# A change to a kernel

A Trainium2 kernel in raw Bass. Each change is traced through the code before it is run; then its result is given, and at the end why.

## The inputs

From the reference program:

~~~python
kernel_name = 'mk_decoder_preln_d2_seqx_r8_0bd736'
~~~

The reference program's inputs, by name, type and shape:

~~~text
x: float32 [16, 256, 128]
ctx_512: float32 [16, 64, 64]
L0_attn_in_proj_w: float32 [512, 128]
L0_attn_conv_w: float32 [256, 1, 4]
L0_attn_conv_b: float32 [256]
L0_attn_x_proj_w: float32 [40, 256]
L0_attn_dt_proj_w: float32 [256, 8]
L0_attn_dt_proj_b: float32 [256]
L0_attn_A_log: float32 [256, 16]
L0_attn_D: float32 [256]
L0_attn_out_proj_w: float32 [128, 256]
L0_attn_gate_w: float32 [8, 128]
L0_attn_w1: float32 [8, 512, 128]
L0_attn_w2: float32 [8, 128, 512]
L0_xattn_Wk: float32 [128, 128]
L0_xattn_bk: float32 [128]
L0_xattn_Wq: float32 [128, 128]
L0_xattn_bq: float32 [128]
L0_xattn_Wv: float32 [128, 128]
L0_xattn_bv: float32 [128]
L0_xattn_Wck: float32 [64, 128]
L0_xattn_bck: float32 [128]
L0_xattn_Wcq: float32 [128, 128]
L0_xattn_bcq: float32 [128]
L0_xattn_Wcv: float32 [64, 128]
L0_xattn_bcv: float32 [128]
L0_xattn_Wp: float32 [128, 128]
L0_xattn_bp: float32 [128]
L0_ffn_clip_x: float32 [1]
L0_ffn_clip_down: float32 [1]
L0_ffn_w_gate: float32 [352, 128]
L0_ffn_w_up: float32 [352, 128]
L0_ffn_w_down: float32 [128, 352]
L1_attn_w_in: float32 [128, 128]
L1_attn_w_out: float32 [128, 128]
L1_attn_w_gate: float32 [128, 128]
L1_attn_b_gate: float32 [128]
L1_attn_log_decay: float32 [64]
L1_attn_frequency: float32 [64]
L1_attn_coupling: float32 [4, 16, 16]
L1_attn_w_mlp1: float32 [512, 128]
L1_attn_b_mlp1: float32 [512]
L1_attn_w_mlp2: float32 [128, 512]
L1_attn_b_mlp2: float32 [128]
L1_attn_ln1_g: float32 [128]
L1_attn_ln1_b: float32 [128]
L1_attn_ln2_g: float32 [128]
L1_attn_ln2_b: float32 [128]
L1_xattn_ln1_g: float32 [128]
L1_xattn_ln1_b: float32 [128]
L1_xattn_ln2_g: float32 [128]
L1_xattn_ln2_b: float32 [128]
L1_xattn_a1_wq: float32 [16, 128, 32]
L1_xattn_a1_wk: float32 [16, 128, 32]
L1_xattn_a1_wv: float32 [16, 128, 32]
L1_xattn_a1_li1_w: float32 [512, 128]
L1_xattn_a1_li1_b: float32 [128]
L1_xattn_a1_lnx_g: float32 [128]
L1_xattn_a1_lnx_b: float32 [128]
L1_xattn_a1_lny_g: float32 [128]
L1_xattn_a1_lny_b: float32 [128]
L1_xattn_a1_ln3_g: float32 [128]
L1_xattn_a1_ln3_b: float32 [128]
L1_xattn_a1_li2_w: float32 [128, 512]
L1_xattn_a1_li2_b: float32 [512]
L1_xattn_a1_li3_w: float32 [512, 128]
L1_xattn_a1_li3_b: float32 [128]
L1_xattn_a2_wq: float32 [16, 128, 32]
L1_xattn_a2_wk: float32 [16, 64, 32]
L1_xattn_a2_wv: float32 [16, 64, 32]
L1_xattn_a2_li1_w: float32 [512, 128]
L1_xattn_a2_li1_b: float32 [128]
L1_xattn_a2_lnx_g: float32 [128]
L1_xattn_a2_lnx_b: float32 [128]
L1_xattn_a2_lny_g: float32 [64]
L1_xattn_a2_lny_b: float32 [64]
L1_xattn_a2_ln3_g: float32 [128]
L1_xattn_a2_ln3_b: float32 [128]
L1_xattn_a2_li2_w: float32 [128, 512]
L1_xattn_a2_li2_b: float32 [512]
L1_xattn_a2_li3_w: float32 [512, 128]
L1_xattn_a2_li3_b: float32 [128]
L1_ffn_Wr: float32 [8, 128]
L1_ffn_W1: float32 [8, 512, 128]
L1_ffn_W2: float32 [8, 128, 256]
~~~

## The kernel

This version passes the check below. Parts that the changes do not touch are left out, as marked.

~~~python
import itertools
import math
from contextlib import ExitStack
import concourse.bass as bass
from concourse import mybir
F32 = mybir.dt.float32
BF16 = mybir.dt.bfloat16
I32 = mybir.dt.int32
U32 = mybir.dt.uint32
ACT = mybir.ActivationFunctionType
ALU = mybir.AluOpType
AX_X = mybir.AxisListType.X
P = 128
NB, L = 16, 256
NT = NB * L // P
# ... lines 16 to 33 left out
class Steps:
# ... lines 35 to 38 left out
    def begin(self, turn):
        if isinstance(turn, int):
            if self.origin is None:
# ... lines 42 to 46 left out
        else:
            if self.origin is None:
# ... lines 49 to 165 left out
def mamba(nc, xres, rt, ident, dram, mtag, store):
# ... lines 167 to 170 left out
    E, T = 8, 8
    LUMPS = NT // T
# ... lines 173 to 177 left out
    with ExitStack() as ctx:
# ... lines 179 to 229 left out
        before = sc.sb("before", [P, P])
# ... lines 231 to 233 left out
        both = sc.sb("both", [P, T, E])
# ... lines 235 to 260 left out
        names = ("weights", "zeroed", "selected", "setup", "step", "h_ready", "xn_ready", "rr_ready", "turned",
# ... lines 262 to 265 left out
                 "consts", "rturned", "rowT_ready", "logits", "lgs_ready", "doubled", "chosen", "split", "shared", "ranked", "slotted",
                 "run_ready", "counted", "route_step")
        S = {n: sc.sem(n) for n in names}
# ... lines 269 to 283 left out
        def routed(t):
            return (t - 6) // 4 if isinstance(t, int) and t in (6, 10, 14) else None
# ... lines 286 to 296 left out
        def _(pool):
# ... lines 298 to 306 left out
                pool.wait_ge(S["means"], 2 if isinstance(t, int) and t == 0 else 4)
                wait(pool, S["xn_ready"], t)
                nc.gpsimd.tensor_tensor(norm.rstd[:], rows(var, t), norm.power[:], ALU.pow).then_inc(norm.rstd_ready, 1)
                pool.wait_ge(norm.rstd_ready, t + 1)
                rstd = norm.rstd[:, :, 0]
                nc.gpsimd.tensor_tensor(shift[:], cols(nmean, t), rstd, ALU.mult).then_inc(S["shifts"], 1)
                st.do(nc.gpsimd.tensor_tensor(ss[:], rows(stat, t)[:, :, 7], rstd, ALU.mult))
                st.do(nc.gpsimd.tensor_tensor(ss[:], ss[:], rstd, ALU.mult))
                st.done(nc.gpsimd.tensor_tensor(rr[:], ss[:], norm.power[:, :, 0], ALU.pow))
                st.hold(spare)
                nc.gpsimd.tensor_scalar(rr[:], rr[:], 1e12 * math.sqrt(C), None, ALU.min).then_inc(S["rr_ready"], 1)
            def split(t, s):
                pool.wait_ge(S["bc_copied"], t + 1)
                pool.wait_ge(S["high_ready"], t + 1)
                wait(pool, S["bc_ready"], (t - 1) * SP)
                st.done(nc.gpsimd.tensor_tensor(bcr[:], bc[:], bc3[s][0:32, :], ALU.subtract))
                st.hold(spare)
                st.done(nc.gpsimd.tensor_copy(bc3[s][32:64, :], bcr[:]))
                st.hold(spare)
                st.do(nc.gpsimd.tensor_copy(bcm[:], bcr[:]))
                nc.gpsimd.tensor_tensor(bc3[s][64:96, :], bcr[:], bcm[:], ALU.subtract).then_inc(S["bc3_ready"], 1)
                pool.wait_ge(S["bc3_ready"], t + 1)
                st.hold(spare)
            def lost_part(t):
                pool.wait_ge(S["kept_part"], 2 * t + 2)
                st.do(nc.gpsimd.tensor_tensor(lost[:], em[:], part[:], ALU.subtract))
                pool.wait_ge(S["mag_ready"], 4 * t + 4)
                nc.gpsimd.tensor_tensor(pos[:], pos[:], lost[:], ALU.add).then_inc(S["pos_ready"], 1)
            def grow(t):
                pool.wait_ge(S["h_ready"], t + 1)
                nc.gpsimd.tensor_tensor(rows(xres, t), rows(xres, t), h[:], ALU.add).then_inc(S["grown"], 1)
            def steps_in(t, s):
                pool.wait_ge(S["lg_ready"], t + 1)
                pool.wait_ge(S["pos_ready"], t + 1)
                wait(pool, S["decayed"], 2 * t)
                nc.gpsimd.tensor_tensor(delta[:], pos[:], lg[:], ALU.add).then_inc(S["delta_ready"], 1)
                pool.wait_ge(S["delta_ready"], t + 1)
                wait(pool, S["bc_used"], (t - 1) * SP + NG)
                nc.gpsimd.tensor_tensor(du[:], delta[:], u[s][:], ALU.mult).then_inc(S["du_ready"], 1)
            def root_out(t):
                pool.wait_ge(S["oss_ready"], t + 1)
                wait(pool, S["x2_ready"], t)
                st.done(nc.gpsimd.tensor_tensor(orr[:], oss[:], norm.power[:, :, 0], ALU.pow))
                st.hold(spare)
                nc.gpsimd.tensor_scalar(orr[:], orr[:], 1e12, math.sqrt(C), ALU.min, ALU.mult).then_inc(S["orr_ready"], 1)
            front(0)
            grow(0)
            split(0, 0)
            lost_part(0)
            steps_in(0, 0)
            exact = dict(allow_small_or_imprecise_dtypes=True)
            pool.iota(col[:], pattern=[[0, T], [1, E]], base=0, channel_multiplier=0, **exact).then_inc(S["consts"], 1)
            pool.iota(first12[:, :, C], pattern=[[1, NT]], base=0, channel_multiplier=NT, **exact).then_inc(S["consts"], 1)
            pool.iota(turn_w[:], pattern=[[0, E], [XW, CAP // XW]], base=0, channel_multiplier=0, **exact).then_inc(S["consts"], 1)
            pool.iota(tile_no[:], pattern=[[1, J], [0, E]], base=0, channel_multiplier=0, **exact).then_inc(S["consts"], 1)
            pool.memset(ones[:], 1.0).then_inc(S["consts"], 1)
            pool.memset(run[:], 0.0).then_inc(S["consts"], 1)
            pool.memset(before[:], 0.0).then_inc(S["consts"], 1)
            pool.wait_ge(S["consts"], 7)
            pool.affine_select(out=before[:], in_=before[:], compare_op=ALU.is_ge, fill=1.0, base=0,
                               pattern=[[-1, P]], channel_multiplier=1).then_inc(S["consts"], 1)
            pool.wait_ge(S["consts"], 8)
            pool.wait_ge(filled, 32 * BLANKS)
            def sets(lump, lo, hi):
                pool.wait_ge(S["doubled"], 2 * lump + 2)
                pool.wait_ge(S["shared"], 2 * lump + 2)
                pool.wait_ge(S["slotted"], lump + 1)
                for i in range(lump * T + lo, lump * T + hi):
                    rt.send(nc, xs, i)
            for t, s, more in batches(pool):
                st.begin(t)
                lot, k = ((t - 7) // 4, (t - 7) % 4) if t >= 7 else (None, 0)
                if more:
                    front(t + 1)
                    grow(t + 1)
                if lot is not None and k < 3:
                    sets(lot, 3 * k, 3 * k + 2)
                if more:
                    split(t + 1, 1 - s)
                    lost_part(t + 1)
# ... lines 387 to 396 stand in the diff
                ac.wait_ge(S["shifts"], t + 1)
                wait(ac, S["grown"], t)
                for g in range(TB):
                    ins = nc.scalar.activation(h[:, g, :], row2(xres, t, g), ACT.Identity, bias=shift[:, g:g + 1],
                                               scale=norm.rstd[:, g, :])
                ins.then_inc(S["h_ready"], 1)
            def unit(t, s):
                ac.wait_ge(S["rr_ready"], t + 1)
                ac.wait_ge(S["h_ready"], t + 1)
                wait(ac, S["turned"], t - 1)
                wait(ac, S["kept"], t - 1)
                for g in range(TB):
                    ins = nc.scalar.activation(xn[s][:, g, :], h[:, g, :], ACT.Copy, scale=rr[:, g:g + 1])
                ins.then_inc(S["xn_ready"], 1)
            def size_out(t):
                ac.wait_ge(S["out_ready"], t + 1)
                wait(ac, S["orr_ready"], t)
                for g in range(TB):
                    ins = nc.scalar.activation(osq[:, g, :], outP[:, g, :], ACT.Square, accum_out=oss[:, g:g + 1])
                ins.then_inc(S["oss_ready"], 1)
            def store(t):
                ac.wait_ge(S["orr_ready"], t + 1)
                for g in range(TB):
                    ins = nc.scalar.activation(row2(first12, t, g)[:, 0:C], outP[:, g, :], ACT.Copy, scale=orr[:, g:g + 1])
                ins.then_inc(S["x2_ready"], 1)
            def rows_in(t):
                ac.wait_ge(S["rturned"], t + 1)
                wait(ac, S["logits"], t)
                nc.scalar.activation(rowT[:], rturnP, ACT.Copy).then_inc(S["rowT_ready"], 1)
            def gates_in(t):
                ac.wait_ge(S["logits"], t + 1)
                nc.scalar.activation(rows(lgs, t), gateP, ACT.Copy).then_inc(S["lgs_ready"], 1)
            def shares(lump):
                mine = first12[:, lump * T:lump * T + T, :]
                wait(ac, rt.sent, 16 * 2 * T * lump)
                nc.scalar.activation(second[:, :, 0:C], mine[..., 0:C], ACT.Copy).then_inc(S["doubled"], 1)
                nc.scalar.activation(second[:, :, C], mine[..., C], ACT.Copy, bias=float(CAP)).then_inc(S["doubled"], 1)
                ac.wait_ge(S["split"], lump + 1)
                for k in range(2):
                    nc.scalar.activation(first12[:, lump * T:lump * T + T, C + 1] if k == 0 else second[:, :, C + 1], apart[:], ACT.Sigmoid, scale=1.0 - 2.0 * k
                                         ).then_inc(S["shared"], 1)
            def turn_in(t):
                ac.wait_ge(S["turned"], t + 1)
                wait(ac, S["projected"], 2 * t)
                nc.scalar.activation(xnT[:, TAPS - 1:], turnP, ACT.Copy).then_inc(S["xnT_ready"], 1)
            def front(t, s, done, between=None, turned=None):
                ac.wait_ge(S["projected"], 2 * t + 1)
                wait(ac, S["yT_ready"], t - 1)
                for c in range(2):
                    ins = nc.scalar.activation(u[s][:, c, :], xmP[:, c, :], ACT.Silu, bias=convb[:, c:c + 1])
                ins.then_inc(S["u_ready"], 1)
                if done is not None:
                    size_out(done)
                ac.wait_ge(S["projected"], 2 * t + 2)
                nc.scalar.activation(sres[s][:], resP[:], ACT.Silu).then_inc(S["sres_ready"], 1)
                ac.wait_ge(S["dbl_ready"], t + 1)
                nc.scalar.activation(dtT[:], dblP[0:8, 1, :], ACT.Copy).then_inc(S["dt_copied"], 1)
                wait(ac, S["bc3_ready"], t)
                wait(ac, S["bc_ready"], (t - 1) * SP)
                nc.scalar.activation(bc3[s][0:32, :], dblP[0:32, 0, :], ACT.Copy).then_inc(S["high_ready"], 1)
                nc.scalar.activation(bc[:], dblP[0:32, 0, :], ACT.Copy).then_inc(S["bc_copied"], 1)
                if turned is not None:
                    rows_in(turned)
                if between is not None:
                    decays(between, 1, 13, NS)
            def soft(t):
                ac.wait_ge(S["pre_ready"], t + 1)
                wait(ac, S["delta_ready"], t)
                wait(ac, S["pos_ready"], t)
                for c in range(2):
                    nc.scalar.activation(mag[:, c, :], xmP[:, c, :], ACT.Abs, bias=dtb[:, c:c + 1]
                                         ).then_inc(S["mag_ready"], 1)
                ac.wait_ge(S["mag_ready"], 4 * t + 2)
                nc.scalar.activation(em[:], mag[:], ACT.Exp, scale=-1.0).then_inc(S["em_ready"], 1)
                ac.wait_ge(S["em_ready"], t + 1)
                nc.scalar.activation(part[:], em[:], ACT.Copy, bias=1.0).then_inc(S["kept_part"], 1)
                ac.wait_ge(S["kept_part"], 2 * t + 1)
                nc.scalar.activation(part[:], part[:], ACT.Copy, bias=-1.0).then_inc(S["kept_part"], 1)
                for c in range(2):
                    nc.scalar.activation(pos[:, c, :], xmP[:, c, :], ACT.Relu, bias=dtb[:, c:c + 1]
                                         ).then_inc(S["mag_ready"], 1)
            def logarithm(t):
                wait(ac, S["delta_ready"], t)
                nc.scalar.activation(lg[:], em[:], ACT.Ln, bias=1.0).then_inc(S["lg_ready"], 1)
            def decays(t, c, lo, hi):
                if c == 0:
                    ac.wait_ge(S["delta_ready"], t + 1)
                    if isinstance(t, int) and t == 0:
                        ac.wait_ge(S["setup"], 2)
                        ac.wait_ge(S["zeroed"], 3)
                if lo == 0:
                    wait(ac, S["scanned"], 2 * t + c - 1)
                for n in range(lo, hi):
                    ins = nc.scalar.activation(decay[c][:, n, 1:], delta[:, c, 1:], ACT.Exp, scale=aneg[:, c, n:n + 1])
                if hi == NS:
                    ins.then_inc(S["decayed"], 1)
            norm_in(0)
            unit(0, 0)
            turn_in(0)
            for q in range(3):
                here = slice(32 * q, 32 * q + 32)
                nc.scalar.activation(sel[here], ident[here, here].unsqueeze(2).to_broadcast([32, 32, P]), ACT.Copy
                                     ).then_inc(S["selected"], 1)
            ac.wait_ge(S["weights"], LOADED)
            front(0, 0, None)
# ... lines 502 to 504 left out
            for t, s, more in batches(ac):
# ... lines 506 to 508 left out
                if more:
# ... lines 510 to 520 left out
                    if routed(t) is not None:
                        shares(routed(t))
                else:
                    decays(t, 1, 0, NS)
                    size_out(t - 1)
                    rows_in(t - 2)
                    gates_in(t - 2)
            for t in (NB - 2, NB - 1):
                if t == NB - 1:
                    size_out(t)
                store(t)
                rows_in(t)
                gates_in(t)
            shares(LUMPS - 1)
        @block.tensor
        def _(pe):
            pe.wait_ge(S["zeroed"], 3)
            def spread(t, s, k):
                r = t * SP + k
                wait(pe, S["bc_used"], r - 1)
                if k == 0:
                    pe.wait_ge(S["bc3_ready"], t + 1)
                line = GN * k if k < 2 * NG else GN * (k - NG)
                for n in range(GN):
                    ins = nc.tensor.matmul(bcP[k % 2][:, n, :], sel[:, line + n, :], bc3[s][:], start=True, stop=True)
                ins.then_inc(S["bc_ready"], 1)
            def front_in(t, s):
                pe.wait_ge(S["xn_ready"], t + 1)
                wait(pe, S["sres_ready"], t)
                for g in range(TB):
                    ins = nc.tensor.transpose(turnP[:, g * P:(g + 1) * P], xn[s][:, g, :], ident[:])
                ins.then_inc(S["turned"], 1)
                pe.wait_ge(S["xnT_ready"], t + 1)
                if isinstance(t, int) and t == 0:
                    pe.wait_ge(S["weights"], LOADED)
                    pe.wait_ge(S["taps"], 1)
                wait(pe, S["delta_ready"], t)
                for c in range(2):
                    for k in range(TAPS):
                        ins = nc.tensor.matmul(xmP[:, c, :], wtap[:, k, c * P:(c + 1) * P], xnT[:, k:k + L],
                                               start=(k == 0), stop=(k == TAPS - 1))
                ins.then_inc(S["projected"], 1)
                wait(pe, S["sres_ready"], t)
                for c in range(2):
                    ins = nc.tensor.matmul(resP[:, c, :], win[:, 256 + c * P:256 + (c + 1) * P], xnT[:, TAPS - 1:],
                                           start=True, stop=True)
                ins.then_inc(S["projected"], 1)
            def front_out(t, s, turned):
                pe.wait_ge(S["u_ready"], t + 1)
                for w, m, j in ((xp_dt, 8, 1), (xp_bc, 32, 0)):
                    for c in range(2):
                        ins = nc.tensor.matmul(dblP[0:m, j, :], w[:, c, :], u[s][:, c, :], start=(c == 0), stop=(c == 1))
                ins.then_inc(S["dbl_ready"], 1)
                if turned is not None:
                    turn_rows(turned)
                pe.wait_ge(S["dt_copied"], t + 1)
                pe.wait_ge(S["bc_copied"], t + 1)
                for c in range(2):
                    ins = nc.tensor.matmul(xmP[:, c, :], dtw[:, c * P:(c + 1) * P], dtT[:], start=True, stop=True)
                ins.then_inc(S["pre_ready"], 1)
                if turned is not None:
                    gates(turned)
            def out(t):
                pe.wait_ge(S["yT_ready"], t + 1)
                for g in range(TB):
                    for c in range(2):
                        ins = nc.tensor.matmul(outP[:, g, :], yT[:, c, g * P:(g + 1) * P], wout[:, c, :],
                                               start=False, stop=(g == TB - 1 and c == 1))
                ins.then_inc(S["out_ready"], 1)
            def turn_rows(t):
                pe.wait_ge(S["x2_ready"], t + 1)
                if t < NB - 2:
                    pe.wait_ge(S["oss_ready"], t + 2)
                wait(pe, S["lgs_ready"], t)
                for g in range(TB):
                    ins = nc.tensor.transpose(rturnP[:, g * P:(g + 1) * P], row(first12, t, g)[:, 0:C], ident[:])
                ins.then_inc(S["rturned"], 1)
            def gates(t):
                pe.wait_ge(S["rowT_ready"], t + 1)
                for g in range(TB):
                    ins = nc.tensor.matmul(gateP[:, g, :], rowT[:, g * P:(g + 1) * P], wr[:], start=True, stop=True)
# ... lines 602 to 608 stand in the diff
                for g in range(1, T):
                    nc.tensor.matmul(rankP[:, g:T, :], ones[:], both[:, 0:T - g, :], start=False, stop=False, skip_group_check=True)
                nc.tensor.matmul(rankP, ones[:], run[:].unsqueeze(1).to_broadcast([P, T, E]), start=False, stop=True,
                                 skip_group_check=True).then_inc(S["ranked"], 1)
# ... lines 613 to 620 stand in the diff
            def sums(t, s, c, lo, hi):
                pe.wait_ge(S["bc_used"], t * SP + (1 + c) * NG + (hi + GN - 1) // GN)
                if lo == 0 and c == 0:
                    wait(pe, S["yT_ready"], t)
                if lo == 0:
                    nc.tensor.matmul(ysumP[:, c, :], dd[:, c, :], u[s][:, c, :], start=True, stop=False)
                for n in range(lo, hi):
                    ins = nc.tensor.matmul(ysumP[:, c, :], ident[:], state[s][:, c, n, :], start=False,
                                           stop=(n == NS - 1))
                if hi == NS:
                    ins.then_inc(S["summed"], 1)
            front_in(0, 0)
            front_out(0, 0, None)
            pe.wait_ge(S["selected"], 3)
            pe.wait_ge(S["skips"], 1)
            spread(0, 0, 0)
# ... lines 637 to 644 stand in the diff
                    spread(t, s, 2)
                    spread(t, s, 3)
                if more:
                    front_in(t + 1, 1 - s)
                spread(t, s, 4)
                spread(t, s, 5)
                if not first:
                    out(t - 1)
                if more:
                    front_out(t + 1, 1 - s, t - 2 if t >= 2 else None)
                else:
                    turn_rows(t - 2)
                    gates(t - 2)
                spread(t, s, 6)
                spread(t, s, 7)
                sums(t, s, 0, 0, 2)
                spread(t, s, 8)
# ... lines 662 to 667 stand in the diff
                    spread(t + 1, 1 - s, 0)
                    sums(t, s, 1, 0, 1)
                    spread(t + 1, 1 - s, 1)
                    sums(t, s, 1, 1, 6)
                    spread(t + 1, 1 - s, 2)
                    sums(t, s, 1, 6, 12)
                    spread(t + 1, 1 - s, 3)
                    sums(t, s, 1, 12, NS)
                else:
                    sums(t, s, 1, 0, NS)
            turn_rows(NB - 2)
            gates(NB - 2)
            carry(NB - 1, 1)
            out(NB - 1)
            turn_rows(NB - 1)
            gates(NB - 1)
            ranks(LUMPS - 1)
            pe.wait_ge(S["run_ready"], LUMPS)
            nc.tensor.matmul(gateP[:, 0, :], ones[:], run[:], start=True, stop=True).then_inc(S["counted"], 1)
        @block.vector
        def _(ve):
            st = Steps(ve, S["step"])
            st.begin(0)
            ve.wait_ge(norm.power_ready, 2)
            def stats(lo, hi):
                st.hold(norm.cell)
                for i in range(lo, hi):
                    st.done(nc.vector.bn_stats(stat[:, i, 0:6], xres[:, i, :]))
                st.hold(norm.cell)
                for i in range(lo, hi):
                    st.done(nc.vector.bn_aggr(stat[:, i, 6:8], stat[:, i, 0:6]))
                st.sync()
                nc.vector.tensor_scalar(var[:, lo:hi], stat[:, lo:hi, 7:8], EPS, None, ALU.add).then_inc(S["means"], 1)
                nc.vector.tensor_scalar(nmean[:, lo:hi], stat[:, lo:hi, 6], -1.0, None, ALU.mult).then_inc(S["means"], 1)
            stats(0, TB)
            ve.wait_ge(S["weights"], LOADED)
            for k in range(TAPS):
                ins = nc.vector.tensor_tensor(wtap[:, k, :], win[:, 0:256], conv[:, k, :], ALU.mult)
            ins.then_inc(S["taps"], 1)
            for c in range(2):
                ins = nc.vector.tensor_scalar(dd[:, c, :], ident[:], dskip[:, c:c + 1], None, ALU.mult)
            ins.then_inc(S["skips"], 1)
            stats(TB, NT)
            ve.wait_ge(S["setup"], 1)
            nc.vector.tensor_scalar(aneg[:], aneg[:], -1.0, None, ALU.mult).then_inc(S["setup"], 1)
            def inputs(t, s, g):
                r = t * SP + g
                ve.wait_ge(S["bc_ready"], r + 1)
                if g == 0:
                    ve.wait_ge(S["du_ready"], t + 1)
                for c in range(2):
                    ins = nc.vector.tensor_tensor(state[s][:, c, GN * g:GN * g + GN, :], bcP[g % 2][:],
                                                  du[:, c:c + 1, :].to_broadcast([P, GN, L]), ALU.mult)
                    if c == 0:
                        st.done(ins)
                ins.then_inc(S["bc_used"], 1)
            def scan(t, s, c):
                ve.wait_ge(S["decayed"], 2 * t + c + 1)
                if c == 0:
                    ve.wait_ge(S["bc_used"], t * SP + NG)
                flat = lambda b: b[:].rearrange("p n l -> p (n l)")
                cells = state[s][:, c].rearrange("p n l -> p (n l)")
                nc.vector.tensor_tensor_scan(cells, flat(decay[c]), cells, 0.0, ALU.mult, ALU.add
                                             ).then_inc(S["scanned"], 1)
            def outputs(t, s, c, g):
                k = (1 + c) * NG + g
                ve.wait_ge(S["bc_ready"], t * SP + k + 1)
                if g == 0:
                    ve.wait_ge(S["scanned"], 2 * t + c + 1)
                part = state[s][:, c, GN * g:GN * g + GN, :]
                nc.vector.tensor_tensor(part, part, bcP[k % 2][:], ALU.mult).then_inc(S["bc_used"], 1)
            def gate(t, s):
                ve.wait_ge(S["summed"], 2 * t + 2)
                ve.wait_ge(S["sres_ready"], t + 1)
                wait(ve, S["out_ready"], t)
                nc.vector.tensor_tensor(yT[:], ysumP[:], sres[s][:], ALU.mult).then_inc(S["yT_ready"], 1)
            rst = Steps(ve, S["route_step"])
            def choose(lump):
                ve.wait_ge(S["lgs_ready"], 4 * lump + 4)
                if lump == 0:
                    ve.wait_ge(S["consts"], 8)
                wide = [P, T, E]
                mine = lgs[:, lump * T:lump * T + T, :]
                left = mine
                for k in range(2):
                    rst.do(nc.vector.tensor_reduce(top[:, k], left[:], AX_X, ALU.max))
                    rst.do(nc.vector.tensor_tensor(seek[:], left[:], top[:, k].to_broadcast(wide), ALU.is_lt))
                    rst.do(nc.vector.scalar_tensor_tensor(out=seek[:], in0=seek[:], scalar=float(E), in1=col[:],
                                                          op0=ALU.mult, op1=ALU.add))
                    rst.do(nc.vector.tensor_reduce(which[:, k], seek[:], AX_X, ALU.min))
                    rst.do(nc.vector.tensor_tensor(hot[:, k], col[:], which[:, k].to_broadcast(wide), ALU.is_equal))
                    if k == 0:
                        rst.do(nc.vector.scalar_tensor_tensor(out=rest[:], in0=hot[:, 0], scalar=-BIG, in1=mine,
                                                              op0=ALU.mult, op1=ALU.add))
                        left = rest
                nc.vector.tensor_tensor(both[:], hot[:, 0], hot[:, 1], ALU.add).then_inc(S["chosen"], 1)
                wait(ve, S["shared"], 2 * lump)
                nc.vector.tensor_tensor(apart[:], top[:, 0, :, 0], top[:, 1, :, 0], ALU.subtract).then_inc(S["split"], 1)
            def slots(lump):
                ve.wait_ge(S["ranked"], lump + 1)
                rst.do(nc.vector.tensor_tensor(found[:], hot[:], rankP.unsqueeze(1).to_broadcast([P, 2, T, E]), ALU.mult))
                rst.do(nc.vector.tensor_reduce(at[:], found[:], AX_X, ALU.add))
                nc.vector.scalar_tensor_tensor(out=idx[:, :, lump * T:lump * T + T], in0=which[:, :, :, 0], scalar=float(CAP), in1=at[:],
                                               op0=ALU.mult, op1=ALU.add).then_inc(S["slotted"], 1)
                rst.do(nc.vector.tensor_reduce(sofar[:], both[:].rearrange("p t e -> p e t"), AX_X, ALU.add))
                nc.vector.tensor_tensor(run[:], run[:], sofar[:], ALU.add).then_inc(S["run_ready"], 1)
            for t, s, more in batches(ve):
                st.begin(t)
                first = isinstance(t, int) and t == 0
                inputs(t, s, 0)
                if routed(t) is not None:
# ... lines 779 to 786 stand in the diff
                scan(t, s, 0)
                for g in range(NG):
                    outputs(t, s, 0, g)
# ... lines 790 to 795 stand in the diff
            ve.wait_ge(S["counted"], 1)
            deep = [P, J, E]
            rst.do(nc.vector.tensor_tensor(full[:], gateP[:, 0, :].unsqueeze(2).to_broadcast([P, E, CAP // XW]), turn_w[:], ALU.is_gt))
            rst.do(nc.vector.tensor_reduce(count[:], full[:], AX_X, ALU.add))
            rst.do(nc.vector.tensor_tensor_scan(ends[:], ones[:, 0:E], count[:], 0.0, ALU.mult, ALU.add))
            rst.do(nc.vector.tensor_tensor(past, tile_no[:], ends[:].unsqueeze(1).to_broadcast(deep), ALU.is_ge))
            rst.do(nc.vector.tensor_reduce(owner[:], past, AX_X, ALU.add))
            rst.do(nc.vector.tensor_tensor(past, past, count[:].unsqueeze(1).to_broadcast(deep), ALU.mult))
            rst.do(nc.vector.tensor_reduce(skipped[:], past, AX_X, ALU.add))
            rst.do(nc.vector.tensor_tensor(place[:], tile_no[:, :, 0], skipped[:], ALU.subtract))
            rst.do(nc.vector.tensor_scalar(place[:], place[:], float(XW), None, ALU.mult))
            rst.do(nc.vector.scalar_tensor_tensor(out=place[:], in0=owner[:], scalar=float(CAP), in1=place[:],
                                                  op0=ALU.mult, op1=ALU.add))
            rst.do(nc.vector.tensor_scalar(owner[:], owner[:], float(E - 1), None, ALU.min))
            nc.vector.tensor_copy(map_row[:], place[:]).then_inc(rt.map_ready, 1)
            nc.vector.tensor_copy(map_own[:], owner[:]).then_inc(rt.map_ready, 1)
def stage1(nc, xres, ident, dram):
    with ExitStack() as ctx:
        rt = Routed(Scope(nc, ctx, "m1r_"), ring=8)
        mamba(nc, xres, rt, ident, dram, "m1_", dram["m1_store"])
        sparse(nc, xres, ident, dram, "m1_", False, dram["m1_store"], rt=rt)
def mlp(nc, xres, ident, dram, tag, src, dst):
    G = 4
    N = NT // G
    W = G * P
    H = 4
    with ExitStack() as ctx:
        sc = Scope(nc, ctx, tag)
        w1 = sc.sb("w1", [P, H, P])
        b1 = sc.sb("b1", [P, H])
        w2 = sc.sb("w2", [P, H, C])
        b2 = sc.sb("b2", [P, C])
        ln = sc.sb("ln", [P, 2])
        norm = Norm(sc, "n_", G)
        xn = [sc.sb(f"xn{s}", [P, G, C]) for s in range(2)]
        seen = sc.sb("seen", [P, 1])
        xT = [sc.sb(f"xT{s}", [P, W]) for s in range(2)]
        act = [sc.sb(f"act{s}", [P, H, W]) for s in range(2)]
        turnP = sc.ps("turnP", [P, W])
        outP = [sc.ps(f"outP{s}", [P, G, C]) for s in range(2)]
        hidP = [sc.ps(f"hidP{s}", [P, W]) for s in range(4)]
        names = ("front_loaded", "loaded", "step", "tail_step", "xn_ready", "turned", "xT_ready", "hidden", "acted", "out", "out_used")
        S = {n: sc.sem(n) for n in names}
        block = ctx.enter_context(nc.Block())
        def row(buf, t, g):
            i = t * G + g
            return buf[:, i, :] if isinstance(i, int) else buf[:, bass.ds(i, 1), :]
        def rows(buf, t):
            return buf[:, G * t:G * t + G, :] if isinstance(t, int) else buf[:, bass.ds(t * G, G), :]
        def groups(eng):
            for j in turns(eng, N // 2, last=1):
                for s in range(2):
                    yield 2 * j + s, s
        def first(t):
            return isinstance(t, int) and t == 0
        def within(t, d):
            return not isinstance(t, int) or t + d < N
        @block.sync
        def _(sp):
            load_all(sp, S["front_loaded"], [(ln[:], dram[tag + "ln"]), (w1[:], dram[tag + "w1"])])
            load_all(sp, S["loaded"], [(b1[:], dram[tag + "b1"]), (w2[:], dram[tag + "w2"]),
                                       (b2[:], dram[tag + "b2"].to_broadcast([P, C]))])
        @block.gpsimd
        def _(pool):
            norm.setup(pool)
            for t in turns(pool, N):
                norm.root(nc, pool, t)
        @block.scalar
        def _(ac):
            def turn_in(t, s):
                ac.wait_ge(S["turned"], t + 1)
                wait(ac, S["hidden"], (t - 1) * H)
                nc.scalar.activation(xT[s][:], turnP[:], ACT.Identity, scale=ln[:, 0:1], bias=ln[:, 1:2]
                                     ).then_inc(S["xT_ready"], 1)
            ac.wait_ge(S["front_loaded"], 32)
            turn_in(0, 0)
            ac.wait_ge(S["loaded"], 48)
            for t, s in groups(ac):
                if within(t, 1):
                    turn_in(t + 1, 1 - s)
# ... lines 876 to 940 left out
def mlp_route(nc, xres, ident, dram, tag, mtag, src, rt, store):
# ... lines 942 to 951 left out
    with ExitStack() as ctx:
# ... lines 953 to 968 left out
        before = sc.sb("before", [P, P])
# ... lines 970 to 975 left out
        both = sc.sb("both", [P, G, E])
# ... lines 977 to 994 left out
        names = ("front_loaded", "loaded", "consts", "step", "xn_ready", "turned", "xT_ready", "hidden", "acted", "out", "out_used",
                 "normed", "rturned", "rowT_ready", "doubled", "logits", "chosen", "split", "shared", "ranked", "slotted", "run_ready", "counted")
        S = {n: sc.sem(n) for n in names}
# ... lines 998 to 1008 left out
        def _(pool):
# ... lines 1010 to 1027 left out
            for t in range(N + 4):
# ... lines 1029 to 1032 left out
                if of(t, 4):
# ... lines 1034 to 1036 left out
                    pool.wait_ge(S["slotted"], r + 1)
# ... lines 1038 to 1071 left out
        def _(pe):
# ... lines 1073 to 1104 left out
            def ranks(r):
                pe.wait_ge(S["chosen"], r + 1)
                wait(pe, S["run_ready"], r)
                nc.tensor.matmul(gateP[:, 1], before[:], both[:], start=True, stop=False, skip_group_check=True)
                for g in range(1, G):
                    nc.tensor.matmul(gateP[:, 1, g:G, :], ones[:], both[:, 0:G - g, :], start=False, stop=False, skip_group_check=True)
                nc.tensor.matmul(gateP[:, 1], ones[:], run[:].unsqueeze(1).to_broadcast([P, G, E]), start=False, stop=True,
                                 skip_group_check=True).then_inc(S["ranked"], 1)
# ... lines 1113 to 1115 left out
            for t in range(N + 4):
# ... lines 1117 to 1120 left out
                if of(t, 4):
                    ranks(t - 4)
# ... lines 1123 to 1131 left out
        def _(ve):
# ... lines 1133 to 1165 left out
            def slots(r):
                ve.wait_ge(S["ranked"], r + 1)
                st.do(nc.vector.tensor_tensor(found[:], hot[:], gateP[:, 1].unsqueeze(1).to_broadcast([P, 2, G, E]), ALU.mult))
                st.do(nc.vector.tensor_reduce(at[:], found[:], AX_X, ALU.add))
                nc.vector.scalar_tensor_tensor(out=idx[:, :, r * G:r * G + G], in0=which[:, :, :, 0], scalar=float(CAP), in1=at[:],
                                               op0=ALU.mult, op1=ALU.add).then_inc(S["slotted"], 1)
                st.do(nc.vector.tensor_reduce(part[:], both[:].rearrange("p g e -> p e g"), AX_X, ALU.add))
                nc.vector.tensor_tensor(run[:], run[:], part[:], ALU.add).then_inc(S["run_ready"], 1)
# ... lines 1174 to 1179 left out
            for t in range(N + 4):
                if of(t, 4):
                    slots(t - 4)
# ... lines 1183 to 1216 left out
class Prepare:
# ... lines 1218 to 1234 left out
    def step(self, ve, st, b, k):
        nc, last = self.nc, k == self.norms
        if k > 0:
# ... lines 1238 to 1240 left out
            if self.affine and k == self.norms - 1:
# ... lines 1242 to 1246 left out
                if self.add_to is not None:
# ... lines 1248 to 1254 left out
def attend_self(nc, ident, dram, tag, hat, base, dst, kind, D, ln, bias, src, affine=None, twice=False):
# ... lines 1256 to 1266 left out
    with ExitStack() as ctx:
# ... lines 1268 to 1306 left out
        S = {n: sc.sem(n) for n in names}
# ... lines 1308 to 1400 left out
        def _(ac):
# ... lines 1402 to 1412 left out
            def take(n, b, s):
# ... lines 1414 to 1423 left out
                elif n in ("Q0", "Q1"):
# ... lines 1425 to 1432 left out
                elif n in ("K0", "K1"):
# ... lines 1434 to 1441 left out
                elif WIDE:
# ... lines 1443 to 1462 left out
            def o_take(t, c):
# ... lines 1464 to 1467 left out
                elif c == 3:
# ... lines 1469 to 1484 left out
        def _(pe):
# ... lines 1486 to 1489 left out
            def make(n, b, s):
# ... lines 1491 to 1505 left out
                elif n in ("Q0", "Q1"):
                    for c in range(2):
                        ins = nc.tensor.matmul(itemP[:, c * L:c * L + L], wq[:, 2 * int(n[1]) + c, :], xqT[:], start=True, stop=True)
                elif n in ("K0", "K1"):
                    for c in range(2):
                        ins = nc.tensor.matmul(itemP[:, c * L:c * L + L], wk[:, 2 * int(n[1]) + c, :], xkT[:], start=True, stop=True)
                elif n in ("V0", "V1"):
# ... lines 1513 to 1515 left out
                elif n in ("R0", "R1"):
# ... lines 1517 to 1558 left out
            def pv(t, s, quad):
# ... lines 1560 to 1564 left out
                elif quad == 0:
# ... lines 1566 to 1680 left out
def attend_cross(nc, ident, dram, tag, hat, base, dst, D, ln, bias, ctx_ln, affine=None, add_to=None):
# ... lines 1682 to 1690 left out
    with ExitStack() as ctx:
# ... lines 1692 to 1735 left out
        S = {n: sc.sem(n) for n in names}
# ... lines 1737 to 1777 left out
        def _(pool):
# ... lines 1779 to 1837 left out
            for t, s in batches(pool):
# ... lines 1839 to 1850 left out
                elif t == NB - 2:
# ... lines 1852 to 1854 left out
        def _(ac):
# ... lines 1856 to 1865 left out
            def take(n, b, s):
# ... lines 1867 to 1875 left out
                elif n in ("Q0", "Q1"):
# ... lines 1877 to 1882 left out
                elif n == "K":
# ... lines 1884 to 1910 left out
            def o_take(t, s, u):
# ... lines 1912 to 1915 left out
                elif u == 3:
# ... lines 1917 to 1935 left out
        def _(pe):
# ... lines 1937 to 1944 left out
            def make(n, b, s):
# ... lines 1946 to 1955 left out
                elif n in ("Q0", "Q1"):
                    for i, c in enumerate((2 * int(n[1]), 2 * int(n[1]) + 1) if WIDE else (0,)):
                        ins = nc.tensor.matmul(itemB[:, i * L:i * L + L], wq[:, c, :], xqT[:], start=True, stop=True)
                elif n == "K":
# ... lines 1960 to 1962 left out
                elif n == "V":
                    pe.wait_ge(S["y_ready"], b + 1)
                    ins = nc.tensor.matmul(itemA[:, 0:OC], y[s][:].rearrange("p a k -> p (a k)"), wv[:], start=True, stop=True)
                elif n in ("R0", "R1"):
# ... lines 1967 to 1996 left out
            def pv(t, s, u):
# ... lines 1998 to 2003 left out
                elif u == 0:
# ... lines 2005 to 2130 left out
    I = 352
# ... lines 2132 to 2178 left out
        S = {n: sc.sem(n) for n in names}
# ... lines 2180 to 2436 left out
        S = {n: sc.sem(n) for n in names}
# ... lines 2438 to 2790 left out
def sparse(nc, xres, ident, dram, tag, glu, store, src=None, rt=None, final=None):
# ... lines 2792 to 2802 left out
    with ExitStack() as ctx:
# ... lines 2804 to 2807 left out
        norm = Norm(sc, "n_", G) if src is None and rt is None else None
# ... lines 2809 to 2812 left out
            before = sc.sb("before", [P, P])
# ... lines 2814 to 2822 left out
            both = sc.sb("both", [P, NT, E])
# ... lines 2824 to 2857 left out
        S = {n: sc.sem(n) for n in names}
# ... lines 2859 to 2875 left out
        def _(sp):
# ... lines 2877 to 2902 left out
            if final is not None:
# ... lines 2904 to 2954 left out
        def _(ve):
            st = Steps(ve, S["step"])
            def front(t):
                if src is None:
# ... lines 2959 to 3202 left out
def kernel(**inputs):
# ... lines 3204 to 3206 left out
    laid = lay_out({k: np.asarray(v) for k, v in inputs.items() if NEEDED is None or k in NEEDED}, np)
# ... lines 3208 to 3217 left out
~~~

## The check

Each version is built for the chip and then run in the instruction-level simulator with its race detector on. The run must end, and the outputs must be finite and agree with the reference within bounds. A version can fail by a data race, a semaphore race, a deadlock, NaN or inf, wrong values, a read of memory that it has not written, or a refusal by the build. The simulator fills memory that was never written with NaN and refuses most reads of bytes that still belong to an earlier tile.

## Change 1, to the kernel above

~~~diff
--- before.py
+++ after.py
@@ -387,10 +387,11 @@
                     steps_in(t + 1, 1 - s)
                 if not (isinstance(t, int) and t == 0):
                     root_out(t - 1)
-                if lot is not None and k < 2:
+                if t == NB - 1:
+                    sets(lot, 2, T)
+                elif lot is not None and k < 2:
                     sets(lot, 3 * k + 2, 3 * k + 3)
             root_out(NB - 1)
-            sets(LUMPS - 2, 3, T)
         @block.scalar
         def _(ac):
             def norm_in(t):
@@ -602,7 +603,7 @@
                 ins.then_inc(S["logits"], 1)
             def ranks(lump):
                 pe.wait_ge(S["chosen"], lump + 1)
-                pe.wait_ge(S["lgs_ready"], 4 * lump + 4)
+                pe.wait_ge(S["lgs_ready"], min(4 * lump + 5, NB))
                 pe.wait_ge(S["x2_ready"], min(4 * lump + 5, NB))
                 wait(pe, S["run_ready"], lump)
                 nc.tensor.matmul(rankP, before[:], both[:], start=True, stop=False, skip_group_check=True)
@@ -613,8 +614,8 @@
             def carry(t, s):
                 wait(pe, S["x2_ready"], t)
                 wait(pe, S["lgs_ready"], t if t == NB - 1 else t - 1)
-                if routed(t + 1) is not None:
-                    pe.wait_ge(S["slotted"], routed(t + 1) + 1)
+                if routed(t) is not None:
+                    pe.wait_ge(S["slotted"], routed(t) + 1)
                 for g in range(TB):
                     ins = nc.tensor.matmul(outP[:, g, :], ident[:], xn[s][:, g, :], start=(g == 0), stop=False)
                 ins.then_inc(S["kept"], 1)
@@ -637,8 +638,6 @@
             spread(0, 0, 1)
             for t, s, more in batches(pe):
                 first = isinstance(t, int) and t == 0
-                if routed(t) is not None:
-                    ranks(routed(t))
                 if not first:
                     carry(t - 1, 1 - s)
                 if first:
@@ -662,6 +661,8 @@
                 sums(t, s, 0, 2, 4)
                 spread(t, s, 9)
                 sums(t, s, 0, 4, NS)
+                if routed(t) is not None:
+                    ranks(routed(t))
                 spread(t, s, 10)
                 spread(t, s, 11)
                 if more:
@@ -779,8 +780,6 @@
                     choose(routed(t))
                 inputs(t, s, 1)
                 inputs(t, s, 2)
-                if routed(t) is not None:
-                    slots(routed(t))
                 inputs(t, s, 3)
                 if not first:
                     gate(t - 1, 1 - s)
@@ -790,6 +789,8 @@
                 scan(t, s, 1)
                 for g in range(NG):
                     outputs(t, s, 1, g)
+                if routed(t) is not None:
+                    slots(routed(t))
             gate(NB - 1, 1)
             choose(LUMPS - 1)
             slots(LUMPS - 1)
~~~

### Trace

1. Hunks in order.
 - Pool: at `t == NB - 1`, `sets(lot, 2, T)` replaces the short set and the trailing `sets(LUMPS - 2, 3, T)`.
 - `ranks`: the `lgs_ready` wait goes from `4 * lump + 4` to `min(4 * lump + 5, NB)`; the `x2_ready` wait is unchanged.
 - `carry`: the `slotted` wait is keyed on `routed(t)` instead of `routed(t + 1)`.
 - PE loop: `ranks(routed(t))` moves from the trip's head to after `sums(t, s, 0, 4, NS)`.
 - Vector: `slots(routed(t))` moves from between `inputs` 2 and 3 to after the last `outputs(t, s, 1, g)`. It reads rankP and writes idx and run.

2. Pool sends. For lot 0, t=7 sends 0..1 and 2, t=8 sends 3..4 and 5, t=9 sends 6..7. Lot 2 starts at t=15 with k=0: `sets(2, 0, 2)`, then `sets(2, 2, 8)`. All eight tiles go out once. The waits there are doubled 6, shared 6 and slotted 3, which trip 14 provides. `root_out(15)` now follows them, and none of those waits needs it. This hunk holds.

3. Does the moved `slots` deadlock? At t=6 PE issues `ranks(0)`, then spreads 10 and 11, and later `spread(7, .., 0..3)` and sums. Vector runs `outputs(6, s, 1, g)`, then waits ranked ≥ 1, which is already issued. In trip 7 PE `carry(6)` waits slotted ≥ 1, and vector reaches `slots(0)` without needing `carry(6)`. The `chosen` wait is met by `choose(0)` early in vector trip 6, on lgs_ready ≥ 4. The wait lgs_ready ≥ 5 needs `gates(4)`, issued in trip 6 by `front_out(7, .., 4)` ahead of `ranks`. No cycle shows.

4. Is rankP protected until slots reads it? The next outP writer is `carry(6)`, which waits slotted ≥ 1. The next `turn_rows` and `gates` follow that carry on PE. Lump 2: `carry(14)` waits slotted ≥ 3. For lump 3, `carry(15)` has `routed(15)` None, and `ranks(3)` comes after it. This side is closed.

5. Which bank does rankP use? Its declaration is left out, but the waits show how banks are shared. `carry` writes outP yet waits for lgs_ready, which is a gateP read. `turn_rows` writes rturnP yet waits oss_ready ≥ t+2, the outP read of the following batch, and also lgs_ready. `ranks` waits for both lgs_ready and x2_ready, and `carry` waits for slotted, a rankP read. These waits fit outP, rturnP, gateP and rankP sharing one bank. The Trainium skill's PSUM page says two engines on one bank and quadrant at once collide even at different addresses.

6. What did x2_ready ≥ 5 cover before? At the head of trip 6 the latest `out` issued was `out(4)` from trip 5. Its last reader is `store(4)`, which makes x2_ready 5. The bank was then free.

7. What is live at the new place? In trip 6 PE has issued `carry(5)`, `out(5)`, `turn_rows(4)` and `gates(4)`. outP now holds batch 5. Its readers are `size_out(5)` (oss_ready 6, awaited in `turn_rows(4)`) and `store(5)`, which makes x2_ready 6. `ranks(0)` waits only `min(4 * 0 + 5, 16)` = 5, already passed by `carry(5)`.

8. Does another wait imply `store(5)`? The scalar loop body is partly left out. `store(5)` needs orr_ready 6, from Pool's `root_out(5)`, which follows `steps_in(7)` and so needs `logarithm(7)`. Hence it falls after `front(7)` and `rows_in(4)`. If it preceded `gates_in(4)`, the earlier PE write `gates(4)` would have nothing separating it from that read in the shared bank. The printed tail has `gates_in(t - 2)` with t = 15, then `store(14)`, so gates_in first. Thus lgs_ready ≥ 5 is met ahead of `store(5)` on ScalarE and does not hold `ranks(0)` behind it. The bc_used waits in sums come from outputs of half 0, which need decays and spreads, not that store.

9. Middle and last moved trips. t=10: `ranks(1)` waits x2_ready ≥ 9 while `store(9)` makes 10. t=14: it waits ≥ 13 while `store(13)` makes 14. Each is one short. After the loop `ranks(3)` waits 16, which is complete.

10. Does start=True in `ranks` spoil batch 5? It clears bits, not data, and `out(5)` has finished accumulating, so values at other columns stay. The fault is the unordered same-bank access of PE write against ScalarE read. Vector's `slots(0)` read of rankP is likewise not ordered with `store(5)`.

11. Weighing: the Pool, carry and slots moves hold. The x2_ready count in `ranks` lags the new position by one batch, leaving the matmuls unordered with `store(t - 1)` reading outP. The forecast is a race report on a PSUM bank; the remaining doubt is the unseen bank layout and scalar loop body.

Verdict before the run: it fails with a data race (chance of passing: 17 in 100).

### Result

The version failed with a data race.

~~~text
PsumBankConflict: PSUM bank conflict (core 0): Activation READ(s1_endsP) and the earlier PE WRITE(s1_endsP) both use PSUM bank 4, partitions 0-31, and nothing orders them: the earlier instruction is PE instruction #758 and engine Activation is only synchronized with PE instructions through #716.
Prior Instruction I-3499 :  PE Matmult out=[dt.float32@s1_endsP_set:[[512, 128], [1, 64]]] in=[dt.float32@s1_run_set:[[8, 128], [0, 8], [1, 8]], dt.float32@s1_ones_set:[[128, 128], [1, 128]]] start_tensor_calc=False stop_tensor_calc=True tile_size=(128, 128) tile_position=(0, 0)  update:S[s1_ranked]++1
Current Instruction I-1737 : ACT Activation wait:S[s1_orr_ready]>=6 out=[dt.float32@m1r_first_set+1300:[[4160, 128], [1, 128]]] in=[dt.float32@s1_endsP_set+256:[[512, 128], [1, 128]], 0, dt.float32@s1_orr_set:[[2, 128], [1, 1]], 0] func=ActivationFunctionType.Copy 
~~~

## Trying a fix

Step 7 found it, with step 9's counts. PE #758 is the last matmul of `ranks(0)`; the Activation waiting orr_ready >= 6 is `store(5)`, both in bank 4. The moved `ranks` needs x2_ready 6, 10 and 14, while `ranks(3)` stays capped at 16.

~~~diff
--- before.py
+++ after.py
@@ -605,5 +605,5 @@
                 pe.wait_ge(S["chosen"], lump + 1)
                 pe.wait_ge(S["lgs_ready"], min(4 * lump + 5, NB))
-                pe.wait_ge(S["x2_ready"], min(4 * lump + 5, NB))
+                pe.wait_ge(S["x2_ready"], min(4 * lump + 6, NB))
                 wait(pe, S["run_ready"], lump)
                 nc.tensor.matmul(rankP, before[:], both[:], start=True, stop=False, skip_group_check=True)
~~~

`ranks(0)` now follows `store(5)`, and lumps 1 and 2 follow `store(9)` and `store(13)`. The new risk is deadlock: `store(5)` needs `root_out(5)`, `out(5)` and the projections of `front_out(7)`, all issued on PE before `ranks(0)`; the scan that the decays need does not wait for spreads 10 and 11. The next x2_ready increment follows `out(6)`, after this wait. Left-out ScalarE lines keep some doubt, but a pass is likely. Chance of passing: 87 in 100.

The patched version passed the check.

The run confirms that the check finds no unordered pair and no deadlock; the patched version was not run on a chip. The patch cures the fault, and `slots`, which waits for ranked, now follows the store as well. It gives up the freedom of `ranks` to run beside `store(5)`, `store(9)` and `store(13)`. The forecast that ScalarE can reach those stores rested partly on left-out lines; the run bears it out. One phrase in it is wrong: `root_out(5)` is not issued on PE but on Pool, after `steps_in(7)`, and nothing printed there waits for `ranks(0)`. No other printed place needs the mend.

## Why change 1 failed

The deciding rule is on the Trainium skill's PSUM page: two engines that access one bank and quadrant at the same time collide even at different columns.

Before the change two waits protected these lines. `ranks(0)` stood ahead of `carry(5)`, where the x2_ready count of 5 covered the last reader of outP. `carry(5)` then waited for slotted ≥ 1, so batch 5 entered outP only after `slots(0)`. The change put `ranks(0)` behind `out(5)` and moved the slotted wait to `carry(6)`, so neither wait kept `store(5)` apart from `ranks(0)`.

On a chip an overlap in time raises `PSUM_COLLISION` and the read mostly returns wrong data (not run).

The trace in hindsight. Steps 7 and 9 decided it, and their counts hold on a recount. Step 5 inferred the shared bank from waits because the declaration is left out; the message settles it for outP and rankP. Step 8 rested on left-out lines of the scalar loop for the place of `store(5)`. The message confirms only that no order exists, not how close in time the two run. Step 10 named a second unordered pair, `slots(0)` against `store(5)`. The message does not report it, and the patched version does not have it: `slots(0)` waits for ranked, and `ranks(0)` now waits for the store. Step 11's statement that the `slots` move holds is therefore too wide: with the patch it holds because the x2_ready count is raised.

To carry over. When matmuls into a shared PSUM bank move past the writes of another tensor in that bank, recount every wait against that tensor's readers for the new batch, and check which wait formerly kept the later readers away.
